# A change to a kernel

A Trainium2 kernel in Tile for eight cores. Each change is traced through the code before it is run; then its result is given, and at the end why.

## The reference

~~~python
import numpy as np
import jax
import jax.numpy as jnp
def _softmax(x, axis=-1):
    return jax.nn.softmax(x, axis=axis)
def _gelu(x):
    return jax.nn.gelu(x, approximate=True)
def _silu(x):
    return jax.nn.silu(x)
def _sigmoid(x):
    return jax.nn.sigmoid(x)
def _layernorm(x, axis=-1, eps=1e-05):
    m = jnp.mean(x, axis=axis, keepdims=True)
    v = jnp.var(x, axis=axis, keepdims=True)
    return (x - m) / jnp.sqrt(v + eps)
def _scatter_add(tgt, idx, src, axis=0):
    return tgt.at[idx].add(src)
def _segment_sum(src, seg, n):
    return jax.ops.segment_sum(src, seg, n)
kernel_name = 'mk_prb_d1_jaxref_r8_01c802'
def setup_float32(seed: int=0):
    np.random.seed(seed)
    _w = jnp.asarray
    def _L0_attn_setup():
        import jax, jax.numpy as jnp
        import numpy as np
        EMBED = 128
        H = 16
        KV = 4
        D = 64
        K_NODES = 4
        TOP_K = 2
        MAXLEN = 1024
        BASE = 10000.0
        SCALE = D ** (-0.5)
        NEG = -1000000000.0
        def _rotate_half(t):
            h = t.shape[-1] // 2
            return jnp.concatenate([-t[..., h:], t[..., :h]], axis=-1)
        def _rope_cache():
            inv_freq = 1.0 / BASE ** (jnp.arange(0, D, 2, dtype=jnp.float32) / D)
            t = jnp.arange(MAXLEN, dtype=jnp.float32)
            freqs = t[:, None] * inv_freq[None, :]
            emb = jnp.concatenate([freqs, freqs], axis=-1)
            return (jnp.cos(emb), jnp.sin(emb))
        key = jax.random.key(0)
        ks = jax.random.split(key, 6)
        B, N = (1, 256)
        x = jax.random.normal(ks[0], (B, N, EMBED), jnp.float32)
        wq = 0.02 * jax.random.normal(ks[1], (EMBED, H * D), jnp.float32)
        wk = 0.02 * jax.random.normal(ks[2], (EMBED, KV * D), jnp.float32)
        wv = 0.02 * jax.random.normal(ks[3], (EMBED, KV * D), jnp.float32)
        wr = 0.02 * jax.random.normal(ks[4], (EMBED, H * K_NODES), jnp.float32)
        wo = 0.02 * jax.random.normal(ks[5], (H * D, EMBED), jnp.float32)
        return {'x': x, 'wq': wq, 'wk': wk, 'wv': wv, 'wr': wr, 'wo': wo}
    _L0_attn_in = _L0_attn_setup()
    def _L0_ffn_setup():
        import jax, jax.numpy as jnp
        import numpy as np
        D_MODEL = 128
        M = 64
        INNER = 16
        key = jax.random.key(0)
        ks = jax.random.split(key, 9)
        def init(k, shape, fan_in):
            bound = 1.0 / np.sqrt(fan_in)
            return jax.random.uniform(k, shape, jnp.float32, -bound, bound)
        x = jax.random.normal(ks[0], (16, 512, D_MODEL), dtype=jnp.float32)
        Win = init(ks[1], (D_MODEL, M), D_MODEL)
        bin_ = init(ks[2], (M,), D_MODEL)
        W1 = init(ks[3], (M, INNER), 1)
        b1 = init(ks[4], (M, INNER), 1)
        W2 = init(ks[5], (M, INNER), INNER)
        b2 = init(ks[6], (M,), INNER)
        Wout = init(ks[7], (M, D_MODEL), M)
        bout = init(ks[8], (D_MODEL,), M)
        return {'x': x, 'Win': Win, 'bin_': bin_, 'W1': W1, 'b1': b1, 'W2': W2, 'b2': b2, 'Wout': Wout, 'bout': bout}
    _L0_ffn_in = _L0_ffn_setup()
    _d = {'L0_attn_x': _L0_attn_in['x'], 'L0_attn_wq': _L0_attn_in['wq'], 'L0_attn_wk': _L0_attn_in['wk'], 'L0_attn_wv': _L0_attn_in['wv'], 'L0_attn_wr': _L0_attn_in['wr'], 'L0_attn_wo': _L0_attn_in['wo'], 'L0_ffn_Win': _L0_ffn_in['Win'], 'L0_ffn_bin_': _L0_ffn_in['bin_'], 'L0_ffn_W1': _L0_ffn_in['W1'], 'L0_ffn_b1': _L0_ffn_in['b1'], 'L0_ffn_W2': _L0_ffn_in['W2'], 'L0_ffn_b2': _L0_ffn_in['b2'], 'L0_ffn_Wout': _L0_ffn_in['Wout'], 'L0_ffn_bout': _L0_ffn_in['bout']}
    _x0 = _d['L0_attn_x']
    _d['L0_attn_x'] = jax.random.normal(jax.random.fold_in(jax.random.key(0), 1), (32, 256, 128), dtype=_x0.dtype)
    del _x0
    return _d
def reference_float32(L0_attn_x, L0_attn_wq, L0_attn_wk, L0_attn_wv, L0_attn_wr, L0_attn_wo, L0_ffn_Win, L0_ffn_bin_, L0_ffn_W1, L0_ffn_b1, L0_ffn_W2, L0_ffn_b2, L0_ffn_Wout, L0_ffn_bout):
    def _L0_attn_ref(x, wq, wk, wv, wr, wo):
        import jax, jax.numpy as jnp
        import numpy as np
        EMBED = 128
        H = 16
        KV = 4
        D = 64
        K_NODES = 4
        TOP_K = 2
        MAXLEN = 1024
        BASE = 10000.0
        SCALE = D ** (-0.5)
        NEG = -1000000000.0
        def _rotate_half(t):
            h = t.shape[-1] // 2
            return jnp.concatenate([-t[..., h:], t[..., :h]], axis=-1)
        def _rope_cache():
            inv_freq = 1.0 / BASE ** (jnp.arange(0, D, 2, dtype=jnp.float32) / D)
            t = jnp.arange(MAXLEN, dtype=jnp.float32)
            freqs = t[:, None] * inv_freq[None, :]
            emb = jnp.concatenate([freqs, freqs], axis=-1)
            return (jnp.cos(emb), jnp.sin(emb))
        B, N, _ = x.shape
        G = H // KV
        q = (x @ wq).reshape(B, N, H, D).transpose(0, 2, 1, 3)
        k = (x @ wk).reshape(B, N, KV, D).transpose(0, 2, 1, 3)
        v = (x @ wv).reshape(B, N, KV, D).transpose(0, 2, 1, 3)
        k = jnp.repeat(k, G, axis=1)
        v = jnp.repeat(v, G, axis=1)
        logits = (x @ wr).reshape(B, N, H, K_NODES).transpose(0, 2, 1, 3)
        tk_vals, tk_idx = jax.lax.top_k(logits, TOP_K)
        tk_w = jax.nn.softmax(tk_vals, axis=-1)
        member = jax.nn.one_hot(tk_idx, K_NODES, dtype=jnp.float32).sum(axis=-2) > 0
        m_i = member.astype(jnp.int32)
        pos = jnp.cumsum(m_i, axis=2) - m_i
        cos_c, sin_c = _rope_cache()
        causal = jnp.tril(jnp.ones((N, N), dtype=bool))
        outs = []
        for n in range(K_NODES):
            p = pos[..., n]
            c = cos_c[p]
            s = sin_c[p]
            qr = q * c + _rotate_half(q) * s
            kr = k * c + _rotate_half(k) * s
            scores = jnp.einsum('bhid,bhjd->bhij', qr, kr) * SCALE
            mk = member[..., n][:, :, None, :]
            scores = jnp.where(causal[None, None] & mk, scores, NEG)
            probs = jax.nn.softmax(scores, axis=-1)
            outs.append(jnp.einsum('bhij,bhjd->bhid', probs, v))
        outs = jnp.stack(outs, axis=3)
        gathered = jnp.take_along_axis(outs, tk_idx[..., None], axis=3)
        y = (tk_w[..., None] * gathered).sum(axis=3)
        y = y.transpose(0, 2, 1, 3).reshape(B, N, H * D)
        return y @ wo
    def _L0_ffn_ref(x, Win, bin_, W1, b1, W2, b2, Wout, bout):
        import jax, jax.numpy as jnp
        import numpy as np
        D_MODEL = 128
        M = 64
        INNER = 16
        s = jnp.einsum('btd,dm->btm', x, Win) + bin_
        h = jax.nn.relu(s[..., None] * W1 + b1)
        g = jnp.einsum('btmh,mh->btm', h, W2) + b2
        out = jnp.einsum('btm,md->btd', g, Wout) + bout
        return out
    x = L0_attn_x
    xn = _layernorm(x, axis=-1)
    x = x + _L0_attn_ref(xn, L0_attn_wq, L0_attn_wk, L0_attn_wv, L0_attn_wr, L0_attn_wo) + _L0_ffn_ref(xn, L0_ffn_Win, L0_ffn_bin_, L0_ffn_W1, L0_ffn_b1, L0_ffn_W2, L0_ffn_b2, L0_ffn_Wout, L0_ffn_bout)
    return x
_drawn_inputs = setup_float32
def setup_float32(seed=0):
    import zlib
    import numpy as np
    out = dict(_drawn_inputs(seed))
    spreads = {}
    factors = {'L0_attn_wq': 8.0, 'L0_attn_wk': 8.0, 'L0_attn_wr': 4.713, 'L0_ffn_bin_': 8.0}
    for name, (base, spread) in spreads.items():
        noise = np.random.default_rng([zlib.crc32(name.encode()), seed]).standard_normal(out[name].shape)
        drawn = base * np.exp(spread * noise) if base else spread * noise
        out[name] = jnp.asarray(drawn.astype(out[name].dtype))
    for name, factor in factors.items():
        out[name] = (out[name] * factor).astype(out[name].dtype)
    return out
def setup_inputs():
    return {k: jnp.asarray(v).astype(jnp.bfloat16) for k, v in setup_float32(0).items()}
def reference(**inputs):
    out = reference_float32(**{k: v.astype(jnp.float32) for k, v in inputs.items()})
    return jax.tree.map(lambda v: v.astype(jnp.bfloat16), out)
~~~

## The kernel

This version passes the check below. Parts that the changes do not touch are left out, as marked.

~~~python
import contextlib
import numpy as np
import ml_dtypes
import concourse.bass as bass
import concourse.tile as tile
from concourse import mybir
BF = mybir.dt.bfloat16
F32 = mybir.dt.float32
ACT = mybir.ActivationFunctionType
ALU = mybir.AluOpType
AX = mybir.AxisListType
NB = 4
# ... lines 13 to 25 stand in the diff
    upper = (k[:, None] < k[None, :]).astype(np.float32)
    ones = np.ones((128, 128), np.float32)
    theta = (1.0 / 10000.0 ** (np.arange(0, 64, 2, dtype=np.float32) / np.float32(64))) / (2 * np.pi)
    theta = theta.astype(np.float32)
    hi = _bf(theta).astype(np.float32)
# ... lines 31 to 53 stand in the diff
        km[h * 8 : h * 8 + 4, 1] = -BIG
        km[h * 8 + 4, 1] = 1.0
    i = np.arange(512) % 64
    r = np.arange(KC)
    causal = np.concatenate(
        [(i[None, :] == r[:, None]).astype(np.float32), -BIG * (i[None, :] > r[:, None])], axis=1)
    return _bf(mats), km, _bf(causal)
def kernel(tc, ins, outs):
    nc = tc.nc
    PE, DVE, POOL, SC = nc.tensor, nc.vector, nc.gpsimd, nc.scalar
# ... lines 64 to 68 left out
    causal_d = nc.inline_tensor(causal_np, name="causal_c")
    with contextlib.ExitStack() as es:
        cp = es.enter_context(tc.sbuf_pool(name="cst", bufs=1))
        dp = es.enter_context(tc.tile_pool(name="dr", bufs=1, space=bass.MemoryType.DRAM))
# ... lines 73 to 77 left out
        wex = cp.tile([128, 1024], BF, name="wex")
        wo2 = cp.tile([128, 8, 128], BF, name="wo2")
# ... lines 80 to 82 left out
        X1 = cp.tile([128, 4, 2, 1024], BF, name="X1")
        X2 = cp.tile([128, 4, 2, 1024], BF, name="X2")
        CT = cp.tile([128, 16, 512], BF, name="CT")
        ST = cp.tile([128, 16, 512], BF, name="ST")
        CQK = cp.tile([128, NB, 2, 512], BF, name="CQK")
        QK = [cp.tile([128, 8, 1024], BF, name=f"QK{i}") for i in range(2)]
        V = cp.tile([128, NB, 4, 2, 65], BF, name="V")
# ... lines 90 to 95 stand in the diff
        pq = ps.enter_context(tc.psum_pool(name="prq", bufs=1))
        wq = pp.tile([128, 1024], BF, name="wq")
        wk = pp.tile([128, 256], BF, name="wk")
        wr = pp.tile([128, 64], BF, name="wr")
# ... lines 100 to 102 left out
        nc.sync.dma_start(out=wr[:], in_=ins["L0_attn_wr"][:, :])
        nc.sync.dma_start(out=wk[:], in_=ins["L0_attn_wk"][:, :])
        nc.sync.dma_start(out=wq[:], in_=ins["L0_attn_wq"][:, :])
# ... lines 106 to 120 stand in the diff
                return [(k, 0, 0, 256, 0)]
            if k < 4:
                return [(k - 2, 1, 0, 192, 64), (k - 2, 3, 384, 64, 192)]
# ... lines 124 to 135 stand in the diff
            mv = pp.tile([128, NBLK, 2], F32, name="mv")
            ve = pp.tile([128, NBLK], F32, name="ve")
            rs = pp.tile([128, NBLK], F32, name="rs")
            warm = pp.tile([128, 1], F32, name="warm")
            POOL.memset(warm[:], 1.0)
            SC.activation(warm[:], warm[:], ACT.Sqrt)
            nb_ = pp.tile([128, NBLK], F32, name="nb_")
            for t in range(NBLK):
                DVE.bn_stats(st[:, t, :], x_sb[:, t, :])
            for t in range(NBLK):
                DVE.bn_aggr(mv[:, t, :], st[:, t, :])
            DVE.tensor_scalar(out=ve[:], in0=mv[:, :, 1], scalar1=1e-5, scalar2=None, op0=ALU.add)
            DVE.reciprocal(ve[:], ve[:])
            SC.activation(rs[:], ve[:], ACT.Sqrt)
            DVE.scalar_tensor_tensor(out=nb_[:], in0=mv[:, :, 0], scalar=-1.0, in1=rs[:], op0=ALU.mult, op1=ALU.mult)
            xnf = pp.tile([128, NBLK, 128], F32, name="xnf")
            xhi = pp.tile([128, NBLK, 128], BF, name="xhi")
            xlo = pp.tile([128, NBLK, 128], BF, name="xlo")
            for t in range(NBLK):
                SC.activation(xhi[:, t, :], x_sb[:, t, :], ACT.Identity, scale=rs[:, t : t + 1], bias=nb_[:, t : t + 1])
                DVE.tensor_scalar(
# ... lines 157 to 163 stand in the diff
                for src, dst in ((xhi, xnT), (xlo, xnl)):
                    tp = pq.tile([128, 512], BF, tag="tp", name="tp", bufs=2)
                    for t in range(4):
                        PE.transpose(tp[:, t * 128 : t * 128 + 128], src[:, 4 * hf + t, :], ident)
                    SC.copy(dst[:, hf * 512 : hf * 512 + 512], tp[:])
# ... lines 169 to 185 left out
            stt(out=u[:, 0], in0=G01, scalar=-2.0, in1=G02, op0=ALU.add, op1=ALU.add)
            stt(out=M[:, :, 0], in0=G03, scalar=-1.0, in1=u[:, 0], op0=ALU.mult, op1=ALU.is_le)
            stt(out=u[:, 1], in0=G12, scalar=-1.0, in1=G13, op0=ALU.add, op1=ALU.add)
            DVE.tensor_tensor(out=M[:, :, 1], in0=G01, in1=u[:, 1], op=ALU.is_le)
            DVE.tensor_tensor(out=u[:, 2], in0=G02, in1=G12, op=ALU.add)
# ... lines 191 to 197 stand in the diff
            PE.matmul(pov[:, :, 1, :], onesm, Mv[:, :, 0, :], start=False, stop=True, skip_group_check=True)
            m4 = M[:].rearrange("p (k h) n -> p k h n", k=NBLK)
            m0, m1, m2, m3 = (m4[:, :, :, i] for i in range(4))
            OA = TM[:, :, 0]
            OB = TM[:, :, 1]
            DVE.tensor_copy(OA[:, :, :, 0], m0)
            DVE.tensor_tensor(out=OA[:, :, :, 1], in0=m1, in1=m0, op=ALU.is_gt)
            DVE.tensor_tensor(out=OA[:, :, :, 2], in0=m2, in1=m3, op=ALU.mult)
            DVE.tensor_tensor(out=OB[:, :, :, 1], in0=m0, in1=m1, op=ALU.mult)
            DVE.tensor_tensor(out=OB[:, :, :, 2], in0=m2, in1=m3, op=ALU.is_gt)
            DVE.tensor_copy(OB[:, :, :, 3], m3)
            pos4 = po[:].rearrange("p k (h n) -> p k h n", n=4)
            for s in range(2):
                pr = pp2.tile([128, NBLK, 16, 4], F32, tag="pr", name="pr")
                DVE.tensor_tensor(out=pr[:], in0=pos4, in1=TM[:, :, s, :, 0:4], op=ALU.mult)
                psl = pp2.tile([128, NBLK, 16], F32, tag="psl", name="psl")
                DVE.tensor_reduce(out=psl[:], in_=pr[:], axis=AX.X, op=ALU.add)
                DVE.tensor_scalar(
                    out=TM[:, :, s, :, 5:8], in0=psl[:].unsqueeze(3).broadcast_to([128, NBLK, 16, 3]),
                    scalar1=-128.0, scalar2=None, op0=ALU.add,
                )
            L4 = L[:].rearrange("p (k h) n -> p k h n", k=NBLK)
            df = pp.tile([128, NBLK, 16, 4], F32, name="df")
# ... lines 221 to 226 left out
            for f in range(2):
                for c in range(2):
                    pj = pq.tile([128, 512], F32, tag="pj", name="pj", bufs=2)
                    PE.matmul(pj[:], wkr[:, f], xnT[:, c * 512 : c * 512 + 512], start=True, stop=True)
                    SC.copy(K1[:, f, c * 512 : c * 512 + 512], pj[:])
# ... lines 232 to 247 stand in the diff
                    for t in range(2):
                        PE.transpose(
                            tq[:, s * 256 + t * 128 : s * 256 + t * 128 + 128],
                            TM[:, 2 * b + t, s].rearrange("p h r -> p (h r)"), ident,
                        )
                SC.copy(CQK[:, b, 0], tq[:])
                DVE.tensor_scalar(
                    out=CQK[:, b, 1], in0=CQK[:, b, 0], scalar1=kmc[:, 0:1], scalar2=kmc[:, 1:2],
                    op0=ALU.mult, op1=ALU.add,
                )
# ... lines 258 to 281 stand in the diff
                DVE.tensor_scalar(
                    out=W[:, :, s, :], in0=th[:], scalar1=(0.5 if s == 0 else -0.5), scalar2=0.5,
                    op0=ALU.mult, op1=ALU.add,
# ... lines 285 to 289 left out
                vp = pq.tile([128, 4, 2, 64], F32, tag="pj", name="vp", bufs=2)
# ... lines 291 to 320 left out
            wt = pq.tile([64, 128], BF, tag="tp", name="wt", bufs=2)
            PE.transpose(wt[:], win[:], ident)
            winT = pp.tile([64, 128], BF, name="winT")
            SC.copy(winT[:], wt[:])
            Df = [D[:, i].rearrange("p m h -> p (m h)") for i in range(3)]
# ... lines 326 to 344 stand in the diff
            PE.matmul(bp[:], onesm[0:1, :], bo[:], start=False, stop=True)
            bsum = pp.tile([128, 128], F32, name="bsum")
            SC.copy(bsum[:], bp[:])
# ... lines 348 to 371 stand in the diff
                x2 = X2[:, q, :, sl].unsqueeze(2).broadcast_to(sh)
                c_ = CT[:, bq].rearrange("p (s i) -> p s i", s=2).unsqueeze(1).broadcast_to(sh)
# ... lines 374 to 393 stand in the diff
                def four():
# ... lines 395 to 400 stand in the diff
            YNs = {}
            Ys = {}
            yTss = {}
            Hs = {}
            def S(j, k):
                b, m, rp = steps[j]
                qk = QK[(j // 2) % 2]
# ... lines 408 to 413 left out
                for n, (kk, t, jb, c0, w, i0, a, z) in enumerate(mms):
                    for hh in range(2):
                        for g in range(2):
                            hd = g * 4 + rp * 2 + hh
                            lw = qk[0:kk, hd, 512 + t * 256 + jb * 64 : 512 + t * 256 + jb * 64 + 64]
                            rh = qk[0:kk, hd, 0:512].rearrange("p (s i) -> p s i", s=2)[:, :, i0 + a : i0 + z]
                            o = su[64 * g : 64 * g + 64, hh, c0 : c0 + 2 * w].rearrange("p (s i) -> p s i", s=2)[:, :, a:z]
                            PE.matmul(
                                o, lw, rh, start=(n == 0), stop=(n == len(mms) - 1), skip_group_check=True,
                                tile_position=(0, 64 * g),
# ... lines 424 to 427 left out
            def tri_mul(j, k):
                pt = PT[j, k]
                segs = unit_cols(k)
                for t, jb, c0, w, i0 in segs[: 1 if k == 4 else 2]:
                    ns = 4 if k == 4 else 2
                    v = pt[:, :, c0 : c0 + ns * w].rearrange("p a (s i) -> p a s i", s=ns)[:, :, :, KC : KC + 4]
# ... lines 434 to 453 stand in the diff
                        PE.matmul(
                            Y[128 - wd : 128, g, yc : yc + 65], pt[rows, hh, c0 : c0 + wd], V[rows, b, jb, m, :],
                            start=(n == 0), stop=(n == len(allm) - 1), skip_group_check=True,
                            tile_position=(64 * g, 128 - wd),
                        )
            def norm(j, hh):
                b, m, rp = steps[j]
                h = 2 * rp + hh
                Yv = Ys[j, hh][:, :, 0:260].rearrange("p g (a c) -> p g a c", c=65)
                rl = yp.tile([128, 2, 2, 2], F32, name="rl")
                DVE.reciprocal(rl[:].rearrange("p g a s -> p g (a s)"), Yv[:, :, :, 64])
                wv_ = W[:, 2 * b : 2 * b + 2, :, 8 * m + h : 8 * m + h + 5 : 4].rearrange("p a s g -> p g a s")
                DVE.tensor_tensor(out=rl[:], in0=rl[:], in1=wv_, op=ALU.mult)
                YN = yp.tile([128, 4, 2, 64], BF, name="YN")
                DVE.tensor_tensor(
                    out=YN[:].rearrange("p a g d -> p g a d"), in0=Yv[:, :, :, 0:64],
                    in1=rl[:].rearrange("p g a s -> p g (a s)").unsqueeze(3).broadcast_to([128, 2, 4, 64]), op=ALU.mult,
                )
                YNs[j, hh] = YN
            def T(j, hh):
                b, m, rp = steps[j]
                h = 2 * rp + hh
                YN = YNs[j, hh]
                if m == 0 and rp == 0 and hh == 0:
                    yTss[b] = yp.tile([128, 8, 256], BF, name="yTs")
                yT = mq.tile([128, 256], F32, name="yT", tag="m")
                for ib in range(2):
                    for s in range(2):
                        PE.matmul(
                            yT[:, ib * 128 : ib * 128 + 128], YN[:, ib * 2 + s].rearrange("p g d -> p (g d)"), ident,
                            start=(ib == 0 and s == 0), stop=(ib == 1 and s == 1), skip_group_check=True,
                        )
                SC.copy(yTss[b][:, m * 4 + h, :], yT[:])
            def ffn(b, c2):
                if c2 == 0:
                    Hs[b] = hp.tile([128, 8, 256], BF, name="H")
                H = Hs[b]
                hq = mq.tile([128, 2, 256], F32, name="hq", tag="m")
                for c in range(2):
                    cc = c2 * 2 + c
                    PE.matmul(hq[:, c], wex[:, cc * 128 : cc * 128 + 128], xnT[:, b * 256 : b * 256 + 256], start=(c == 0), stop=(c == 1), skip_group_check=True)
# ... lines 495 to 510 stand in the diff
                )
                ev = op_.tile([128, 8, 256], BF, name="ev", tag="ev", bufs=2)
                with tc.collective(replica_groups=[list(range(8))], shared_outs=[ev[:]], sems=1) as cc:
                    (recv,) = cc.sems
                    cc.remote_dma_broadcast_einops(ev[:], ob[:], remote_sem=recv, repeat="R p f -> S p R f")
                    cc.wait_inc(recv, 16, acquire=[ev[:]])
                ov = out.rearrange("(r b) (t p) e -> b t p r e", b=NB, p=128)
                for t in range(2):
                    nc.sync.dma_start(out=ov[b, t], in_=ev[:, :, t * 128 : t * 128 + 128])
# ... lines 520 to 559 stand in the diff
~~~

## The check

Each version is built for the chip and then run in the instruction-level simulator with its race detector on. The run must end, and the outputs must be finite and agree with the reference within bounds. A version can fail by a data race, a semaphore race, a deadlock, NaN or inf, wrong values, a read of memory that it has not written, or a refusal by the build. The simulator fills memory that was never written with NaN and refuses most reads of bytes that still belong to an earlier tile. Tile gives a tile its slot at its first write; tiles of one tag take their slots in the order in which the code first writes them, while other ready work may be reordered; a deadlock over slots is found when the kernel is built.

## Change 1, to the kernel above

~~~diff
--- before.py
+++ after.py
@@ -13,13 +13,14 @@
 NBLK = 8
 BIG = 1.0e30
 MAGIC = 12582912.0
+SAFE = (8.0 * 74.0) ** 2
 KN = 69
 KC = 128 - KN
 def input_shard_spec():
     return {"L0_attn_x": (("core_a", "core_b", "hbm"), None, None)}
 def _bf(a):
     return np.asarray(a, dtype=np.float32).astype(ml_dtypes.bfloat16)
-NMAT = 17
+NMAT = 13
 def _consts():
     ident = np.eye(128, dtype=np.float32)
     k = np.arange(128)
@@ -31,23 +32,19 @@
     mid = _bf(theta - hi).astype(np.float32)
     lo = _bf(theta - hi - mid).astype(np.float32)
     ang = np.zeros((2, 4, 128, 128), np.float32)
-    wrap = np.zeros((2, 2, 128, 128), np.float32)
     for h in range(16):
         for tb in range(2):
-            for r, v in ((5, hi), (6, mid), (7, lo)):
-                ang[tb, h // 4, h * 8 + r, (h % 4) * 32 : (h % 4) * 32 + 32] = v
-                wrap[tb, h // 8, h * 8 + r, (h % 8) * 16 : (h % 8) * 16 + 16] = v[:16]
-            if tb == 1:
-                ang[tb, h // 4, h * 8 : h * 8 + 4, (h % 4) * 32 : (h % 4) * 32 + 32] = 0.25
-                wrap[tb, h // 8, h * 8 : h * 8 + 4, (h % 8) * 16 : (h % 8) * 16 + 16] = 0.25
-    nsel = np.zeros((2, 128, 128), np.float32)
-    for h in range(8):
-        for f in range(16):
-            nsel[h // 4, h * 16 + f, (h % 4) * 32 + f] = -1.0
+            for lh in range(2):
+                q = h // 8 * 2 + lh
+                c = slice((h % 8) * 16, (h % 8) * 16 + 16)
+                for r, v in ((5, hi), (6, mid), (7, lo)):
+                    ang[tb, q, h * 8 + r, c] = v[lh * 16 : lh * 16 + 16]
+                if tb == 1:
+                    ang[tb, q, h * 8 : h * 8 + 4, c] = 0.25
+    same = (k[:, None] // 16 == k[None, :] // 16).astype(np.float32)
     tri4 = ((k % 64)[:, None] <= np.arange(KC, KC + 4)[None, :]).astype(np.float32)
     mats = np.concatenate(
-        [ident, upper, ones] + [nsel[g] for g in range(2)] + [ang[t, q] for t in range(2) for q in range(4)]
-        + [wrap[t, m] for t in range(2) for m in range(2)] + [tri4], axis=1)
+        [ident, upper, ones, -ident] + [ang[t, q] for t in range(2) for q in range(4)] + [same, tri4], axis=1)
     km = np.zeros((128, 2), np.float32)
     for h in range(16):
         km[h * 8 : h * 8 + 4, 0] = BIG
@@ -90,6 +87,8 @@
         W = cp.tile([128, NBLK, 2, 16], F32, name="W")
         kd = dp.tile([2, 128, 1024], BF, name="kd")
         cd = [dp.tile([128, 1024], BF, name=f"cd{b}") for b in range(NB)]
+        rp_ = es.enter_context(tc.sbuf_pool(name="rope", bufs=2))
+        kp = es.enter_context(tc.sbuf_pool(name="qkr", bufs=2))
         ps = contextlib.ExitStack()
         pp = ps.enter_context(tc.sbuf_pool(name="pro", bufs=1))
         pp2 = ps.enter_context(tc.sbuf_pool(name="pro2", bufs=2))
@@ -106,15 +105,17 @@
         nc.sync.dma_start(out=wv[:], in_=ins["L0_attn_wv"][:, :])
         nc.sync.dma_start(out=mats[:, 384:], in_=mats_d[:, 384:])
         nc.sync.dma_start(out=kmc[:], in_=km_d[:, :])
+        for i in range(2):
+            nc.sync.dma_start(out=QK[i][KN:128], in_=causal_d[:, :].unsqueeze(1).broadcast_to([KC, 8, 1024]))
         K1 = pp.tile([128, 2, 1024], BF, name="K1")
         wqr = pp.tile([128, 4, 2, 128], BF, name="wqr")
         wkr = pp.tile([128, 2, 128], BF, name="wkr")
         def mat(i):
             return mats[:, i * 128 : i * 128 + 128]
         ident, upper, onesm = mat(0), mat(1), mat(2)
-        nsel = [mat(3 + g) for g in range(2)]
-        ang = [[mat(5 + 4 * t + q) for q in range(4)] for t in range(2)]
-        wrap = [[mat(13 + 2 * t + m) for m in range(2)] for t in range(2)]
+        nident = mat(3)
+        ang = [[mat(4 + 4 * t + q) for q in range(4)] for t in range(2)]
+        same = mat(12)
         tri4 = mats[:, NMAT * 128 : NMAT * 128 + 4]
         def unit_cols(k):
             if k < 2:
@@ -124,12 +125,18 @@
             return [(0, 2, 0, 128, 128), (1, 2, 256, 128, 128)]
         with ps:
             TM = pp.tile([128, NBLK, 2, 16, 8], BF, name="TM")
-            POOL.tensor_copy(wkr[:].rearrange("p f (g d) -> p g f d", g=4), wk[:].rearrange("p (g f d) -> p g f d", g=4, f=2))
+            for f in range(2):
+                for l in range(2):
+                    POOL.tensor_copy(
+                        wkr[:, f].rearrange("p (m l g d) -> p l m g d", m=2, l=2, g=2)[:, l],
+                        wk[:].rearrange("p (m g f l d) -> p f l m g d", m=2, g=2, f=2, l=2)[:, f, l],
+                    )
             for q in range(4):
-                POOL.tensor_copy(
-                    wqr[:, q].rearrange("p f (h d) -> p f h d", h=4),
-                    wq[:].rearrange("p (g h f d) -> p g f h d", g=4, h=4, f=2)[:, q],
-                )
+                for f in range(2):
+                    POOL.tensor_copy(
+                        wqr[:, q, f].rearrange("p (h d) -> p h d", h=8),
+                        wq[:].rearrange("p (m h f l d) -> p m l f h d", m=2, h=8, f=2, l=2)[:, q // 2, q % 2, f],
+                    )
             POOL.memset(TM[:].rearrange("p a b c d -> p (a b c d)"), 0.0)
             xnl = pp.tile([128, 1024], BF, name="xnl")
             st = pp.tile([128, NBLK, 6], F32, name="st")
@@ -157,7 +164,7 @@
                     out=xnf[:, t, :], in0=x_sb[:, t, :], scalar1=mv[:, t, 0:1], scalar2=rs[:, t : t + 1],
                     op0=ALU.subtract, op1=ALU.mult,
                 )
-            lp = pq.tile([128, NBLK, 64], F32, tag="rt", name="lp", bufs=2)
+            lp = pq.tile([128, NBLK, 64], F32, tag="rt", name="lp", bufs=1)
             for hf in range(2):
                 s = slice(4 * hf, 4 * hf + 4)
                 DVE.tensor_sub(xlo[:, s, :], xnf[:, s, :], xhi[:, s, :])
@@ -191,7 +198,7 @@
             DVE.tensor_tensor(out=M[:, :, 2], in0=G23, in1=u[:, 2], op=ALU.is_ge)
             stt(out=u[:, 3], in0=G03, scalar=-1.0, in1=G13, op0=ALU.add, op1=ALU.add)
             stt(out=M[:, :, 3], in0=G23, scalar=-1.0, in1=u[:, 3], op0=ALU.mult, op1=ALU.is_ge)
-            po = pq.tile([128, NBLK, 64], F32, tag="rt", name="po", bufs=2)
+            po = pq.tile([128, NBLK, 64], F32, tag="rt", name="po", bufs=1)
             PE.matmul(po[:].rearrange("p a n -> p (a n)"), upper, M[:].rearrange("p a n -> p (a n)"), start=True, stop=False, skip_group_check=True)
             Mv = M[:].rearrange("p (b t h) n -> p b t (h n)", b=NB, t=2)
             pov = po[:].rearrange("p (b t) n -> p b t n", t=2)
@@ -232,16 +239,49 @@
                 nc.sync.dma_start(out=kd[f], in_=K1[:, f, :])
             for q in range(4):
                 for f, X in ((0, X1), (1, X2)):
-                    nc.sync.dma_start(
-                        out=X[:, q, 1, :],
-                        in_=kd[f, 32 * q : 32 * q + 32, :].unsqueeze(0).broadcast_to([4, 32, 1024]),
-                    )
-            for q in range(4):
-                for f, X in ((0, X1), (1, X2)):
-                    for c in range(2):
+                    for g in range(2):
+                        r0 = (q * 2 + g) * 16
+                        nc.sync.dma_start(
+                            out=X[64 * g : 64 * g + 64, q, 1, :],
+                            in_=kd[f, r0 : r0 + 16, :].unsqueeze(0).broadcast_to([4, 16, 1024]),
+                        )
+            for c in range(2):
+                for q in range(4):
+                    for f, X in ((0, X1), (1, X2)):
                         pj = pq.tile([128, 512], F32, tag="pj", name="pj", bufs=2)
                         PE.matmul(pj[:], wqr[:, q, f], xnT[:, c * 512 : c * 512 + 512], start=True, stop=True)
-                        SC.copy(X[:, q, 0, c * 512 : c * 512 + 512], pj[:])
+                        dst = X[:, q, 0, c * 512 : c * 512 + 512]
+                        if c == 0:
+                            SC.copy(dst, pj[:])
+                        else:
+                            DVE.tensor_copy(dst, pj[:])
+            nrm = pp.tile([128, 2, 2, 2], F32, name="nrm")
+            for m in range(2):
+                for kq in range(2):
+                    sqs = []
+                    for lh in range(2):
+                        for X in (X1, X2):
+                            sq_ = pp2.tile([128, 1024], BF, tag="sq", name="sq", bufs=4)
+                            xx = X[:, 2 * m + lh, kq, :]
+                            POOL.tensor_tensor(out=sq_[:], in0=xx, in1=xx, op=ALU.mult)
+                            sqs.append(sq_)
+                    for c in range(2):
+                        np_ = pq.tile([128, 512], F32, tag="pj", name="np_", bufs=2)
+                        for n, sq_ in enumerate(sqs):
+                            PE.matmul(np_[:], same, sq_[:, c * 512 : c * 512 + 512], start=(n == 0), stop=(n == 3))
+                        DVE.tensor_reduce(out=nrm[:, m, kq, c : c + 1], in_=np_[:], axis=AX.X, op=ALU.max)
+            nm = pp.tile([128, 2, 2], F32, name="nm")
+            DVE.tensor_tensor(out=nm[:], in0=nrm[:, :, :, 0], in1=nrm[:, :, :, 1], op=ALU.max)
+            pm = pp.tile([128, 2], F32, name="pm")
+            DVE.tensor_tensor(out=pm[:], in0=nm[:, :, 0], in1=nm[:, :, 1], op=ALU.mult)
+            pmb = pp.tile([128, 1], BF, name="pmb")
+            DVE.tensor_reduce(out=pmb[:], in_=pm[:], axis=AX.X, op=ALU.max)
+            pmt = pq.tile([1, 128], BF, tag="tp", name="pmt", bufs=2)
+            PE.transpose(pmt[:], pmb[:], ident)
+            pmx = pp.tile([1, 1], F32, name="pmx")
+            DVE.tensor_reduce(out=pmx[:], in_=pmt[:], axis=AX.X, op=ALU.max)
+            unsafe = pp.tile([1, 1], mybir.dt.int32, name="unsafe")
+            DVE.tensor_scalar(out=unsafe[:], in0=pmx[:], scalar1=SAFE, scalar2=None, op0=ALU.is_gt)
             def slot_rows(b):
                 tq = pq.tile([128, 512], BF, tag="tp", name="tq", bufs=2)
                 for s in range(2):
@@ -258,24 +298,19 @@
                 nc.sync.dma_start(out=cd[b][:], in_=CQK[:, b].rearrange("p a x -> p (a x)"))
             def tables(b, m):
                 for tb, dst in ((0, ST), (1, CT)):
-                    wp = pq.tile([128, 512], F32, tag="rt", name="wp", bufs=2)
-                    PE.matmul(wp[:], wrap[tb][m], CQK[:, b, 0], start=True, stop=True)
-                    nn = pp2.tile([128, 512], BF, tag="nn", name="nn", bufs=3)
-                    DVE.tensor_scalar(out=nn[:], in0=wp[:], scalar1=MAGIC, scalar2=-MAGIC, op0=ALU.add, op1=ALU.add)
-                    for g in range(2):
-                        q = 2 * m + g
-                        ap_ = pq.tile([128, 512], F32, tag="ang", name="ang", bufs=2)
-                        PE.matmul(ap_[:], ang[tb][q], CQK[:, b, 0], start=True, stop=False)
-                        PE.matmul(ap_[:], nsel[g], nn[:], start=False, stop=True)
+                    for lh in range(2):
+                        q = 2 * m + lh
+                        ap_ = pq.tile([128, 512], F32, tag="ang", name="ang", bufs=3)
+                        PE.matmul(ap_[:], ang[tb][q], CQK[:, b, 0], start=True, stop=True)
+                        if lh == 0:
+                            nn = pp2.tile([128, 512], BF, tag="nn", name="nn", bufs=3)
+                            DVE.tensor_scalar(out=nn[:], in0=ap_[:], scalar1=MAGIC, scalar2=-MAGIC, op0=ALU.add, op1=ALU.add)
+                            PE.matmul(ap_[:], nident, nn[:], start=False, stop=True, skip_group_check=True)
                         SC.activation(dst[:, b * 4 + q, :], ap_[:], ACT.Sin, scale=6.2831845)
             for b in range(NB):
                 slot_rows(b)
                 for m in range(2):
                     tables(b, m)
-            for i in range(2):
-                nc.sync.dma_start(
-                    out=QK[i][KN:128], in_=causal_d[:, :].unsqueeze(1).broadcast_to([KC, 8, 1024])
-                )
             th = pp.tile([128, NBLK, 16], F32, name="th")
             SC.activation(th[:], dd[:], ACT.Tanh, scale=0.5)
             for s in range(2):
@@ -326,19 +361,19 @@
             for c in range(2):
                 we = pq.tile([128, 512], F32, tag="pj", name="we", bufs=2)
                 PE.matmul(we[:], winT[:], Df[0][:, c * 512 : c * 512 + 512], start=True, stop=True)
-                SC.copy(wex[:, c * 512 : c * 512 + 512], we[:])
+                DVE.tensor_copy(wex[:, c * 512 : c * 512 + 512], we[:])
             for c4 in range(2):
                 w2p = pq.tile([128, 4, 128], F32, tag="pj", name="w2p", bufs=2)
                 for c in range(4):
                     cc = c4 * 4 + c
                     PE.matmul(w2p[:, c], Df[1][:, cc * 128 : cc * 128 + 128], wou[:], start=(c == 0), stop=(c == 3), skip_group_check=True)
-                SC.copy(wo2[:, c4 * 4 : c4 * 4 + 4], w2p[:])
-            fbp = pq.tile([128, 8], F32, tag="rt", name="fbp", bufs=2)
+                DVE.tensor_copy(wo2[:, c4 * 4 : c4 * 4 + 4], w2p[:])
+            fbp = pq.tile([128, 8], F32, tag="rt", name="fbp", bufs=1)
             for c in range(8):
                 PE.matmul(fbp[:, c : c + 1], Df[0][:, c * 128 : c * 128 + 128], sb[:, 0:1], start=(c == 0), stop=False, skip_group_check=True)
                 PE.matmul(fbp[:, c : c + 1], Df[2][:, c * 128 : c * 128 + 128], onesm[0:64, 0:1], start=False, stop=(c == 7), skip_group_check=True)
             DVE.tensor_copy(fb[:], fbp[:])
-            bp = pq.tile([128, 128], F32, tag="rt", name="bp", bufs=2)
+            bp = pq.tile([128, 128], F32, tag="rt", name="bp", bufs=1)
             b2b = pp.tile([64, 128], BF, name="b2b")
             POOL.tensor_copy(b2b[:], sb[:, 1:2].broadcast_to([64, 128]))
             PE.matmul(bp[:], b2b[:], wou[:], start=True, stop=False)
@@ -348,24 +383,22 @@
             POOL.tensor_tensor(
                 out=xb[:], in0=x_sb[:], in1=bsum[:].unsqueeze(1).broadcast_to([128, NBLK, 128]), op=ALU.add
             )
-        with contextlib.ExitStack() as ms:
-            rp_ = ms.enter_context(tc.sbuf_pool(name="rope", bufs=2))
-            kp = ms.enter_context(tc.sbuf_pool(name="qkr", bufs=2))
-            ppool = ms.enter_context(tc.sbuf_pool(name="pp", bufs=12))
-            yp = ms.enter_context(tc.sbuf_pool(name="yn", bufs=2))
-            hp = ms.enter_context(tc.sbuf_pool(name="ffh", bufs=2))
-            op_ = ms.enter_context(tc.sbuf_pool(name="outp", bufs=2))
-            sq = ms.enter_context(tc.psum_pool(name="psc", bufs=2))
-            yq = ms.enter_context(tc.psum_pool(name="psy", bufs=1))
-            mq = ms.enter_context(tc.psum_pool(name="psm", bufs=2))
             def mask_rows(o):
                 b, m = o // 2, o % 2
                 nc.sync.dma_start(
                     out=QK[o % 2][64:KN], in_=cd[b][:].rearrange("(m h r) x -> m r h x", m=2, r=8)[m, 0:5]
                 )
-            def rope(b, q, add):
+            rds = {(n, h): dp.tile([128, 1024], BF, name=f"rd{n}_{h}") for n in range(4 * NB) for h in range(2)}
+            def fetch(n):
+                for half in range(2):
+                    r0 = 32 * half + 16 * (n % 2)
+                    nc.sync.dma_start(
+                        out=QK[n // 2 % 2][r0 : r0 + 16], in_=rds[n, half][:].rearrange("(h f) x -> f h x", h=8)
+                    )
+            def rope(n, add):
+                o, lh = n // 2, n % 2
+                b, q = o // 2, o % 2 * 2 + lh
                 bq = b * 4 + q
-                dst = QK[(b * 2 + q // 2) % 2]
                 sh = [128, 2, 2, 256]
                 sl = slice(b * 256, b * 256 + 256)
                 x1 = X1[:, q, :, sl].unsqueeze(2).broadcast_to(sh)
@@ -374,20 +407,16 @@
                 s_ = ST[:, bq].rearrange("p (s i) -> p s i", s=2).unsqueeze(1).broadcast_to(sh)
                 prod = []
                 def mul(nm, a, t):
-                    o = rp_.tile(sh, BF, name=nm, tag="prod", bufs=6)
-                    DVE.tensor_tensor(out=o[:], in0=a, in1=t, op=ALU.mult)
-                    prod.append(o)
+                    o_ = rp_.tile(sh, BF, name=nm, tag="prod", bufs=6)
+                    DVE.tensor_tensor(out=o_[:], in0=a, in1=t, op=ALU.mult)
+                    prod.append(o_)
                 def summed(half):
                     r = kp.tile(sh, BF, name=f"r{half}", tag=f"r{half}")
                     add.tensor_tensor(
                         out=r[:], in0=prod[2 * half][:], in1=prod[2 * half + 1][:],
                         op=ALU.add if half else ALU.subtract,
                     )
-                    for h in range(4):
-                        nc.sync.dma_start(
-                            out=dst[32 * half : 32 * half + 32, (q % 2) * 4 + h, :],
-                            in_=r[32 * h : 32 * h + 32].rearrange("p a s i -> p (a s i)"),
-                        )
+                    nc.sync.dma_start(out=rds[n, half][:], in_=r[:].rearrange("p a s i -> p (a s i)"))
                 def two():
                     mul("x2s", x2, s_)
                     summed(0)
@@ -395,6 +424,58 @@
                     mul("x1s", x1, s_)
                     summed(1)
                 return [lambda: mul("x1c", x1, c_), two, lambda: mul("x2c", x2, c_), four]
+            def lead_in():
+                mask_rows(0)
+                mask_rows(1)
+                for n in range(4):
+                    for f in rope(n, DVE if n < 2 else POOL):
+                        f()
+                    if n < 3:
+                        fetch(n)
+            lead_in()
+            rv = nc.values_load(unsafe[0:1, 0:1], min_val=0, max_val=1)
+            with tc.If(rv > 0):
+                MX = pp.tile([128, NBLK, 2, 16], F32, name="MX")
+                for o in range(2 * NB):
+                    b, m = o // 2, o % 2
+                    if o > 0:
+                        mask_rows(o)
+                        for n in (2 * o, 2 * o + 1):
+                            for f in rope(n, POOL):
+                                f()
+                            fetch(n)
+                    qk = QK[o % 2]
+                    for hd in range(8):
+                        for s in range(2):
+                            for ib in range(2):
+                                nj = 128 * (ib + 1)
+                                sm_ = pq.tile([128, 2, 256], F32, tag="pj", name="sm_", bufs=2)
+                                PE.matmul(
+                                    sm_[:, :, 0:nj], qk[0:KN, hd, s * 256 + ib * 128 : s * 256 + ib * 128 + 128],
+                                    qk[0:KN, hd, 512:1024].rearrange("p (t j) -> p t j", t=2)[:, :, 0:nj],
+                                    start=True, stop=True,
+                                )
+                                dg = sm_[:, :, nj - 128 : nj]
+                                DVE.scalar_tensor_tensor(
+                                    out=dg, in0=upper.unsqueeze(1).broadcast_to([128, 2, 128]), scalar=-BIG, in1=dg,
+                                    op0=ALU.mult, op1=ALU.add,
+                                )
+                                DVE.tensor_reduce(
+                                    out=MX[:, 2 * b + ib, s, 8 * m + hd : 8 * m + hd + 1], in_=sm_[:, :, 0:nj],
+                                    axis=AX.XY, op=ALU.max,
+                                )
+                DVE.tensor_scalar(out=TM[:, :, :, :, 4], in0=MX[:], scalar1=-1.0, scalar2=None, op0=ALU.mult)
+                for b in range(NB):
+                    slot_rows(b)
+                lead_in()
+        with contextlib.ExitStack() as ms:
+            ppool = ms.enter_context(tc.sbuf_pool(name="pp", bufs=12, reuse_waits="tile"))
+            yp = ms.enter_context(tc.sbuf_pool(name="yn", bufs=2, reuse_waits="tile"))
+            hp = ms.enter_context(tc.sbuf_pool(name="ffh", bufs=2, reuse_waits="tile"))
+            op_ = ms.enter_context(tc.sbuf_pool(name="outp", bufs=2, reuse_waits="tile"))
+            sq = ms.enter_context(tc.psum_pool(name="psc", bufs=2, reuse_waits="tile"))
+            yq = ms.enter_context(tc.psum_pool(name="psy", bufs=1, reuse_waits="tile"))
+            mq = ms.enter_context(tc.psum_pool(name="psm", bufs=2, reuse_waits="tile"))
             steps = [(b, m, rp) for b in range(NB) for m in range(2) for rp in range(2)]
             NS = len(steps)
             PT = {}
@@ -434,20 +515,24 @@
                     DVE.tensor_tensor(
                         out=v, in0=v, in1=tri4.unsqueeze(1).unsqueeze(1).broadcast_to([128, 2, ns, 4]), op=ALU.mult
                     )
-            def PV(j, hh):
+            def PV(j, hh, part):
                 b, m, rp = steps[j]
                 P = [PT[j, k] for k in range(5)]
-                Y = yq.tile([128, 2, 512], F32, name="Y")
-                Ys[j, hh] = Y
+                if part == 0:
+                    Ys[j, hh] = yq.tile([128, 2, 512], F32, name="Y")
+                Y = Ys[j, hh]
                 big, small = [], []
                 for s in range(2):
                     for t in range(2):
                         p0, p1, p2 = P[t], P[2 + t], P[4]
-                        big += [(0, s, p0, s * 256, 0), (1, s, p0, s * 256 + 128, 0), (1, s, p1, s * 192 + 64, 1),
-                                (1, s, p2, t * 256 + s * 128, 2)]
+                        big += [(0, 0, s, p0, s * 256, 0), (0, 1, s, p0, s * 256 + 128, 0), (1, 1, s, p1, s * 192 + 64, 1),
+                                (2, 1, s, p2, t * 256 + s * 128, 2)]
                         small += [(0, s, p1, s * 192, 1), (1, s, p1, 384 + s * 64, 3)]
+                big = [x[1:] for x in sorted(big, key=lambda x: x[0])]
                 allm = [(x, 128) for x in big] + [(x, 64) for x in small]
                 for n, ((ib, s, pt, c0, jb), wd) in enumerate(allm):
+                    if n // 12 != part:
+                        continue
                     for g in range(2):
                         rows = slice(64 * g, 64 * g + 64)
                         yc = (ib * 2 + s) * 65
@@ -495,16 +580,20 @@
                 for c in range(2):
                     cc = c2 * 2 + c
                     DVE.tensor_scalar(out=H[:, cc, :], in0=hq[:, c], scalar1=fb[:, cc : cc + 1], scalar2=0.0, op0=ALU.add, op1=ALU.max)
-            def finish(b):
+            Os = {}
+            def mix(b, c0, c1):
                 H, yTs = Hs[b], yTss[b]
-                o = mq.tile([128, 2, 128], F32, name="o", tag="m")
-                n = 0
-                for c in range(16):
+                if c0 == 0:
+                    Os[b] = mq.tile([128, 2, 128], F32, name="o", tag="m")
+                for c in range(c0, c1):
                     for ib in range(2):
                         lw = (H[:, c] if c < 8 else yTs[:, c - 8])[:, ib * 128 : ib * 128 + 128]
                         rw = wo2[:, c, :] if c < 8 else wo[:, c - 8, :]
-                        PE.matmul(o[:, ib], lw, rw, start=(n == 0), stop=(n == 31), skip_group_check=True)
-                        n += 1
+                        PE.matmul(
+                            Os[b][:, ib], lw, rw, start=(c == 0 and ib == 0), stop=(c == 15 and ib == 1), skip_group_check=True
+                        )
+            def finish(b):
+                o = Os[b]
                 ob = op_.tile([128, 256], BF, name="ob", tag="ob", bufs=4)
                 DVE.tensor_tensor(
                     out=ob[:].rearrange("p (a e) -> p a e", a=2), in0=o[:], in1=xb[:, 2 * b : 2 * b + 2, :], op=ALU.add
@@ -520,40 +609,52 @@
             man = ms.enter_context(
                 tc.manual_schedule(engines={mybir.EngineType.PE, mybir.EngineType.Activation, mybir.EngineType.DVE})
             )
-            mask_rows(0)
-            for q in range(2):
-                for f in rope(0, q, DVE):
-                    f()
             for j in range(NS + 1):
+                p = j - 1
+                live = j < NS
                 mul = []
-                o = j // 2 + 1
-                if o < NS // 2:
-                    if j % 2 == 0:
-                        mask_rows(o)
-                    mul = rope(o // 2, 2 * (o % 2) + j % 2, POOL)
+                if j + 3 < NS:
+                    if (j + 3) % 2 == 0:
+                        mask_rows((j + 3) // 2)
+                    fetch(j + 3)
+                if j + 4 < NS:
+                    mul = rope(j + 4, POOL)
+                pb, pr = p // 4, p % 4
                 for k in range(5):
-                    if j < NS:
+                    if live:
                         S(j, k)
-                    if k == 0 and j > 0:
-                        tri_mul(j - 1, 4)
-                    if j < NS and k > 0:
+                    if k == 0 and p >= 0:
+                        tri_mul(p, 4)
+                    if live and k > 0:
                         tri_mul(j, k - 1)
-                    if mul:
+                    if p >= 0:
+                        if k == 0:
+                            if p > 0:
+                                T(p - 1, 1)
+                            PV(p, 0, 0)
+                        if k == 1:
+                            PV(p, 0, 1)
+                            norm(p, 0)
+                            if p > 0 and pr == 0:
+                                mix(pb - 1, 8, 12)
+                        if k == 2:
+                            if p > 0 and pr == 0:
+                                mix(pb - 1, 12, 16)
+                                finish(pb - 1)
+                            if pr == 3:
+                                mix(pb, 0, 4)
+                        if k == 3:
+                            T(p, 0)
+                            PV(p, 1, 0)
+                            if pr == 3:
+                                mix(pb, 4, 8)
+                        if k == 4:
+                            PV(p, 1, 1)
+                            norm(p, 1)
+                    if live and k == 2:
+                        ffn(j // 4, j % 4)
+                    if mul and k != 2:
                         mul.pop(0)()
-                    if k == 0 and j > 1:
-                        T(j - 2, 1)
-                        if (j - 2) % 4 == 3:
-                            finish((j - 2) // 4)
-                    if j > 0:
-                        if k == 1:
-                            PV(j - 1, 0)
-                            norm(j - 1, 0)
-                        if k == 2:
-                            T(j - 1, 0)
-                        if k == 3:
-                            PV(j - 1, 1)
-                            norm(j - 1, 1)
-                    if k == 4 and j < NS:
-                        ffn(j // 4, j % 4)
             T(NS - 1, 1)
+            mix(NB - 1, 8, 16)
             finish(NB - 1)
~~~

### Trace

1. The hunks, in order.
 - Constants: `SAFE`, `NMAT` 17 to 13. `wrap` and `nsel` go, `nident` and `same` come, and `ang` is relaid as 16 frequencies by 8 heads.
 - Pools `rope` and `qkr` open before the prologue. The causal DMA into `QK[i][KN:128]` moves up.
 - `wkr`, `wqr` are repacked. `rt` goes from 2 to 1 bank, `ang` from 2 to 3.
 - `X1`/`X2` fill by 16-row blocks. A norm bound gives `pmx` and `unsafe`. `tables` wraps in place.
 - Some SC copies move to DVE.
 - `rope` writes DRAM tiles `rds`; the new `fetch(n)` copies them into QK. `lead_in`, `values_load` and a `tc.If` fallback are added.
 - Main pools take `reuse_waits="tile"`. PV splits in two parts, `finish` splits into `mix` and `finish`, and the main loop gets new lookahead.

2. Constants. The pieces are ident, upper, ones, -ident (4), ang (8), same (1), which makes 13, followed by 4 columns of tri4. `ang` starts at `mat(4)`, `same` is `mat(12)`, and tri4 is at `NMAT * 128`. The indices agree.

3. Does the head layout agree on both sides? For `q = 2m + lh`, angle column `(h % 8) * 16 + f` carries theta[lh*16+f]. `wqr` picks `[:, q // 2, q % 2, f]` as (h d), giving partition h*16+d. `wkr` packs (m l g d), so row block `(q * 2 + g) * 16` is KV head 2m+g, half l. It is repeated 4 times into partitions 64g to 64g+63, which are heads 4g..4g+3 of unit m. Those are the query heads of that KV head.

4. PSUM in the prologue: tp 2, pj 2, rt 1, ang 3 is 8 banks. With `rt` at one slot, lp is followed by po, fbp, bp in first-write order. `po` needs M, which comes from the logits; whether the lp reader precedes it lies in left-out lines. In the printed lines po is read by `pr` before fbp is written.

5. Wrapping in `tables`. The first matmul has start and stop, DVE reads `ap_` into nn, then `PE.matmul(ap_[:], nident, nn[:], start=False, ...)`. The first matmul set the written bits of all 512 columns, so the third adds. Its bank is the tile's own, and tracked dependencies on `ap_` and `nn` order PE against DVE. Only lh = 0 is wrapped. For lh = 1, theta is at most 0.01/6.283 = 0.0016 turns, positions lie in -128..127, and adding 0.25 gives under 0.46 turns. No wrap is needed, and nn is an integer of about 20, exact in bf16.

6. The norm block. `sq_` is tag `sq`, 4 buffers, four per group, all read before the next group rewrites. `nrm[:, m, kq, c]` is written for all 8 entries before `nm` reads. `pmt` is [1,128] BF from a BF input, as a transpose needs. GpSimd multiplies only SBUF tiles; DVE reduces PSUM with one PSUM input. These operands are legal.

7. Space: rope adds 6 x 2 KiB and qkr 4 x 2 KiB alongside the prologue, with 8 KiB of `sq`, while mats shrinks by 1 KiB. The total cannot be formed with tiles left out.

8. `rds` and `fetch`. `rope(n)` stores [128,1024] as (h f) x, and `fetch` reads f h x into rows `32 * half + 16 * (n % 2)`. Row 32*half+16*lh+f is exactly the head dimension. The DMA reading `rds` follows its write in trace order, and the tile is tracked.

9. Who reads QK while `fetch` writes it? `QK = [... for i in range(2)]`. `S` uses `QK[(j // 2) % 2]`, and both steps 2o and 2o+1 of unit o need all rows of that unit. `fetch(n)` writes `QK[n // 2 % 2]`. `lead_in` fetches n = 0, 1 into QK[0], n = 2 into QK[1], and sets masks 0 and 1.
 - j = 0: j+3 = 3, fetch(3) into QK[1]; S(0) reads QK[0]. This is fine.
 - j = 1: j+3 = 4 is even, so `mask_rows(2)` writes `QK[0][64:KN]`, then `fetch(4)` writes QK[0] rows 0..15 and 32..47. Both calls stand above `for k in range(5)`, so they are traced before S(1,k), which reads `qk = QK[(1 // 2) % 2]` = QK[0].
 
 Is rds[4] ready by then? `rope(4)` is issued during j = 0 and its four parts are popped at k = 0, 1, 3, 4, so the fetch carries unit 2's data.

10. Could an order elsewhere still give S(1) the old bytes? Dependencies follow the trace: the DMA must wait for S(0)'s reads, and S(1)'s matmuls must wait for the DMA. The manual schedule covers PE, Activation and DVE, and does not make S(1) precede a write traced earlier. Tile therefore orders it faithfully, and in the wrong sense. There is no race, and no cycle, since the fetch needs only S(0) and rope(4).

11. What S(1) computes: batch 0, m 0, rp 1, with rows 0..15, 32..47 and 64..68 from batch 1, and rows 16..31, 48..63 from batch 0. Both query and key columns are overwritten, so scores stay finite. They are mixtures under batch 1's routing mask, then multiplied with batch 0's V and W.
 - Middle trip, j = 7: fetch(10) and mask_rows(5) write QK[1] (10//2 = 5); S(7) reads QK[(7//2)%2] = QK[1]. It breaks the same way.
 - j = 11: fetch(14) to QK[1]; S(11) reads QK[1]. j = 13: 16 is not below NS = 16, so it is untouched.
 - Even j, as j = 2: fetch(5) to QK[0]; S(2) reads QK[1]. Fine.
 
 Odd steps 1 to 11 are thus corrupted: six of sixteen steps.

12. The remaining loop. PV: 16 big and 8 small give 24, split at `n // 12`; part 0 writes first in the same Y. `mix` holds `o` in tag m of two slots while hq and two yT pass; Tile takes slots from the free pool, so the other slot turns over. H and yTss are complete before the chunks of `mix` that read them. The last `mix(NB - 1, 8, 16)` follows T(NS - 1, 1).

13. Weighing. The fetch one unit too early at every odd j up to 11 is certain on every schedule. It leaves finite, initialised and ordered data, so wrong values are expected. The doubt is the weight of attention in the output against the bound; wq, wk and wr are scaled up so that scores and routing matter, and six steps of sixteen are affected. Space and the new fallback block are lesser risks of a build refusal.

Verdict before the run: it gives wrong values (chance of passing: 9 in 100).

### Result

The version gave wrong values.

~~~text
AssertionError: relative error 5.501412e-02 > 2e-2
assert 0.0550141194608334 < 0.02
~~~

## Trying a fix

Step 9 found it: `fetch(j + 3)` and its `mask_rows` precede odd `S(j, k)` while targeting the same QK buffer, the likely source of relative error 0.0550 against 0.02. They must follow the last `S(j, k)`; moving both below the k loop keeps the lookahead.

~~~diff
--- before.py
+++ after.py
@@ -614,8 +614,4 @@
                 live = j < NS
                 mul = []
-                if j + 3 < NS:
-                    if (j + 3) % 2 == 0:
-                        mask_rows((j + 3) // 2)
-                    fetch(j + 3)
                 if j + 4 < NS:
                     mul = rope(j + 4, POOL)
@@ -656,4 +652,8 @@
                     if mul and k != 2:
                         mul.pop(0)()
+                if j + 3 < NS:
+                    if (j + 3) % 2 == 0:
+                        mask_rows((j + 3) // 2)
+                    fetch(j + 3)
             T(NS - 1, 1)
             mix(NB - 1, 8, 16)
~~~

Odd j now writes unit `(j + 3) // 2` only after all five `S(j, k)` reads. Fetches 4 and 5 follow S(1) and S(2), both before S(4); fetch(3) still precedes S(2). No tile or byte is added. Each fetch waits only for earlier scores and an earlier rope, so no cycle appears. The remaining risk is a second numerical error in the repacking or the split accumulation that the first one hid. Chance of passing: 90 in 100.

The patched version passed the check.

The pass confirms the cause and, with it, that no second error puts the output past the bound; the patched version was not run on a chip. The patch cures the fault and keeps the change. It gives up a little: for even j the fetch fills the other buffer and had no need to move, and it now stands behind the stores of `rope(j + 4)` in trace order.

## Why change 1 failed

The rule is trace order: a write traced before a read of the same buffer is ordered before it, so every read of the old unit has to be traced ahead of the refill. For odd j, (j + 3) // 2 is two units ahead, which in two alternating buffers is the one in use.

The kernel before change 1 wrote, in its main loop, only unit `j // 2 + 1`, always in the other buffer.

A chip would give wrong values too (not run), since the ordered program itself is wrong.

The trace in hindsight. The cause reached is the real one. Steps 9, 10 and 11 decided it and hold: the early refill, the absence of a race or a cycle, and the count of six odd steps.

The first result settles the fear of a build refusal over space or the fallback block, since the program ran to the comparison. The two results together settle the doubt whether six bad steps would cross the bound. The pass of the patched version shows that moving the two calls is enough. Whether the `tc.If` arm was taken is not settled. Step 4 rested partly on left-out lines for the reader of `lp`.

To carry over. When a prefetch into two alternating buffers is moved further ahead, compute the written and the read buffer index for odd and even trips, and check that every read of the old contents is traced before the overwrite; Tile orders what the code writes, even when that order is wrong.
